# A change to a kernel

A Trainium2 kernel in raw Bass. Each change is traced through the code before it is run; then its result is given, and at the end why.

## The inputs

From the reference program:

~~~python
kernel_name = 'mk_sandwich_d4_jaxref_r8_c25b3a'
~~~

The reference program's inputs, by name, type and shape:

~~~text
L0_attn_x: float32 [1, 2048, 128]
L0_attn_ln1_w: float32 [128]
L0_attn_ln1_b: float32 [128]
L0_attn_ln2_w: float32 [128]
L0_attn_ln2_b: float32 [128]
L0_attn_time_decay: float32 [128]
L0_attn_time_first: float32 [128]
L0_attn_tmk: float32 [128]
L0_attn_tmv: float32 [128]
L0_attn_tmr: float32 [128]
L0_attn_att_kw: float32 [128, 128]
L0_attn_att_vw: float32 [128, 128]
L0_attn_att_rw: float32 [128, 128]
L0_attn_att_ow: float32 [128, 128]
L0_attn_f_tmk: float32 [128]
L0_attn_f_tmr: float32 [128]
L0_attn_f_kw: float32 [512, 128]
L0_attn_f_rw: float32 [128, 128]
L0_attn_f_vw: float32 [128, 512]
L0_ffn_Win: float32 [128, 64]
L0_ffn_bin_: float32 [64]
L0_ffn_W1: float32 [64, 16]
L0_ffn_b1: float32 [64, 16]
L0_ffn_W2: float32 [64, 16]
L0_ffn_b2: float32 [64]
L0_ffn_Wout: float32 [64, 128]
L0_ffn_bout: float32 [128]
L1_attn_wq: float32 [128, 128]
L1_attn_wk: float32 [128, 128]
L1_attn_wv: float32 [128, 128]
L1_attn_wo: float32 [128, 128]
L1_attn_wg1: float32 [128, 8]
L1_attn_wg2: float32 [8, 128]
L1_attn_norm_w: float32 [128]
L1_ffn_k0: bool [256, 512]
L1_ffn_k1: bool [512, 512]
L1_ffn_k2: bool [512, 128]
L1_ffn_s0: float32 []
L1_ffn_s1: float32 []
L1_ffn_s2: float32 []
L2_attn_in_proj_weight: float32 [3072, 128]
L2_attn_in_proj_bias: float32 [3072]
L2_attn_out_proj_weight: float32 [128, 1024]
L2_attn_out_proj_bias: float32 [128]
L2_ffn_router_w: float32 [64, 128]
L2_ffn_e_bias: float32 [64]
L2_ffn_Wg: float32 [64, 128, 64]
L2_ffn_Wu: float32 [64, 128, 64]
L2_ffn_Wd: float32 [64, 64, 128]
L2_ffn_SWg: float32 [128, 128]
L2_ffn_SWu: float32 [128, 128]
L2_ffn_SWd: float32 [128, 128]
L3_attn_in_proj_w: float32 [512, 128]
L3_attn_conv_w: float32 [256, 1, 4]
L3_attn_conv_b: float32 [256]
L3_attn_x_proj_w: float32 [32, 256]
L3_attn_dt_proj_w: float32 [256, 256]
L3_attn_dt_proj_b: float32 [256]
L3_attn_A_log: float32 [256, 16]
L3_attn_D_param: float32 [256]
L3_attn_out_proj_w: float32 [128, 256]
L3_ffn_gate_w: float32 [16, 128]
L3_ffn_gate_bias: float32 [16]
L3_ffn_w1: float32 [16, 64, 128]
L3_ffn_w2: float32 [16, 128, 64]
L3_ffn_w3: float32 [16, 64, 128]
L3_ffn_ws1: float32 [64, 128]
L3_ffn_ws2: float32 [128, 64]
L3_ffn_ws3: float32 [64, 128]
~~~

## The kernel

This version passes the check below. Parts that the changes do not touch are left out, as marked.

~~~python
from contextlib import ExitStack, contextmanager
import concourse.bass as bass
import numpy as np
from concourse import mybir
P = 128
T = 2048
N = 512
CHUNKS = T // N
TILES = N // P
PAD = 4
LEAD = 3
F32 = mybir.dt.float32
# ... lines 13 to 39 left out
CENTRE_BANKS = (1, 2, 1, 3) + (1, 3) * 4
COMB_BANK = 2
TURNS = [(0, c) for c in range(CHUNKS)] + [(r, c) for half in ((0, 1), (2, 3)) for r in range(1, 5) for c in half]
TURNS += [(5, c) for c in range(CHUNKS)]
SLOTS = (1, 0, 2, 3, 1, 0)
TURNS7 = [(r, c) for half in ((0, 1), (2, 3)) for r in range(9) for c in half]
FIRST7 = 33
TURN7 = 4 * FIRST7
LAST7 = [TURNS7.index((8, c)) for c in range(CHUNKS)]
HALF_LOADED = (None, "row_loaded0", "row_loaded1", "row_loaded2", "row_loaded3")
TURN_BANKS = (2, 3, 6, 7)
ROWS_BEFORE = (512, 512, 64, 64)
ROOTS5 = [("post", 0), ("post", 1), ("post", 2), ("pre", 0), ("post", 3), ("pre", 1), ("pre", 2), ("pre", 3)]
SETUP = {name: i + 1 for order in (("bias_bank", "nam_wc_bank", "nam_bias_bank", "wo_bank", "wg_bank", "mo_bank"),
                                   ("bias_ready", "nam_wc", "nam_bias", "mo_ready"),
                                   ("zeroed", "rest_ready", "decay_negated", "nam_setup", "wo_read", "setup2",
                                    "f_setup")) for i, name in enumerate(order)}
FR_BANKS = (0, 1, 2, 5)
FK_BANKS = (4, 3)
FV_BANK, NAM_S_BANK, CENTRE_BANK = 0, 1, 7
ROOT_BANKS = (5, 6)
NAM_BANKS = (2, 3, 4, 0)
Q_BANKS = (7, 1)
BIG = 1e30
C_BANK = 5
DA_BANKS = (2, 3, 6)
# ... lines 66 to 72 stand in the diff
    [("kw", 128), ("vw", 128), ("rw", 128), ("ow", 128), ("frw", 128), ("fkw", 512), ("fvw", 512),
     ("vec", 12)],
    [("win", 128), ("wout", 128), ("w1", 8), ("b1", 8), ("w2", 8), ("bin", 1), ("b2", 1), ("bout", 1)],
    [("wq", 128), ("wk", 128), ("wv", 1024), ("wg1", 8), ("wg2", 128), ("wo", 128), ("norm_w", 1),
     ("head_sum", 1024), ("head_mean", 128)],
    [("s", 3)],
    [("wv", 1024), ("wo", 1024), ("bv", 8), ("bo", 1)],
    [("router", 64), ("bias", 64), ("before", 64)],
    [("wx", 256), ("conv", 8), ("wz", 256), ("wbc", 192), ("wdt", 512), ("wout", 256),
     ("conv_b", 2), ("dt_b", 2), ("a_log", 32), ("d", 2)],
    [("router", 16), ("bias", 16), ("before", 64)],
]
AT = []
for _cols in LAYOUT:
    _at, _o = {}, 0
    for _name, _w in _cols:
        _at[_name] = (_o, _o + _w)
        _o += _w
    AT.append(_at)
WIDTH = [sum(w for _, w in cols) for cols in LAYOUT]
PAIR = 3 * 128
DERIVED = 1024
ARENA = [4 * 1024, 4 * 1024]
def cols(c, off=0, n=N):
    return bass.ds(c * N + off, n) if not isinstance(c, int) else slice(c * N + off, c * N + off + n)
class Chain:
# ... lines 99 to 103 left out
    def wait(self, but=0):
# ... lines 105 to 156 left out
def sandwich(nc, x, out, weights, bools, moe0, moe1, consts, selectors, rope):
    ctx = ExitStack()
    with ctx:
        def sb(name, shape, dt=F32):
            return ctx.enter_context(nc.sbuf_tensor(name, shape, dt))
        names = """w_loaded bools_loaded tables_loaded consts_loaded x_loaded pair_loaded0 pair_loaded1
# ... lines 163 to 172 left out
            za_ready dt_bank dt_ready dl_ready du_ready bc_bank bc_step exp_clipped bcp_ready b_copied
            cb_bank da_ready db_ready hs_done hc_ready hc_pool c_loaded0 c_loaded1 sum_done carry_saved x_parts dut_bank x_bank
            x_hi_ready x_split gu_hi_ready gu_split d_hi_ready d_split hh_ready hl_ready sc_copied qr_ready
            a1_split a2_split yg_ready sum_ready back_ready setup_bank setup_read setup_done c_read comb_in
# ... lines 177 to 198 left out
        ps = ctx.enter_context(nc.psum_tensor("ps", [P, 8, N], F32))
        ident, centring, averaging = (const[:, i * 128:(i + 1) * 128] for i in range(3))
        sel_bc = sel
        def W(layer, name, a=0, b=None):
            lo, hi = AT[layer][name]
            return arena[layer % 2][:, lo + a:(hi if b is None else lo + b)]
# ... lines 205 to 208 left out
        def turned(a, n_experts):
            per_bank = N // n_experts
            at = (a % per_bank) * n_experts
            return ps[:, 4 + a // per_bank, at:at + n_experts]
# ... lines 213 to 267 left out
        w7_hi = [parts[:, home, at * PAIR:(at + 1) * PAIR] for home, at in split7]
        w7_lo = [parts[:, home, (at + 1) * PAIR:(at + 2) * PAIR] for home, at in split7]
# ... lines 270 to 296 left out
        def decays(step, i):
            return inflow(step)[:, i, :] if step in BY_PE else flow_bank(step, i)
        def flow(step, i):
            return flow_bank(step, i) if step in BY_PE else inflow(step)[:, i, :]
# ... lines 301 to 304 left out
        def du_turned(c, a, i):
            at = c % 2 * 1024 + a * 2 * P + i * P
            return g[:, 8, at:at + P]
        def b_diag(step):
            use = BY_PE.index(step) % 2
# ... lines 310 to 317 left out
        def c_copy(step):
            k = BY_POOL.index(step) % 2
            return sq[:, k * N:(k + 1) * N]
        def by_pool(step):
            return sum(k <= step for k in BY_POOL)
        def by_dve(step):
            return step + 1 - by_pool(step)
        def by_pe(step):
            return sum(k <= step for k in BY_PE)
# ... lines 327 to 330 left out
        def diag_parts(step):
            return 3 + 5 * (step // 16) + BY_PE.index(step) % 3 + 1
        block = ctx.enter_context(nc.Block())
        @block.sync
        def _(sp):
# ... lines 336 to 341 left out
            for layer in range(LAYERS):
# ... lines 343 to 348 left out
                if layer == 5:
                    sp.wait_ge(s["setup_done"], SETUP["f_setup"])
# ... lines 351 to 364 left out
                if layer == 4:
                    sp.dma_start(sel[:, :, :], selectors[:, 0:32, :]).then_inc(s["tables_loaded"], 16)
                if layer == 2:
                    sp.dma_start(g[:, 10:12, 0:T], rope[:, :, :]).then_inc(s["tables_loaded"], 16)
                if layer == 6:
# ... lines 370 to 372 left out
                    def load_c(k):
                        step = BY_POOL[k]
# ... lines 375 to 380 left out
                    for step in range(STEPS):
# ... lines 382 to 388 left out
                        if step not in BY_PE:
# ... lines 390 to 394 left out
                        if step - 6 in BY_POOL[:-2]:
                            load_c(by_pool(step - 6) + 1)
                if layer == 7:
# ... lines 398 to 402 left out
                    for half in range(2):
# ... lines 404 to 407 left out
                        for r in range(1, 9):
# ... lines 409 to 413 left out
                            if use == 3:
                                sp.wait_ge(s["hs_done"], 2 * STEPS)
                            for j in range(2):
                                row = 64 + 2 * (r - 1) + j
                                sp.dma_start(coef7[use % 4][64 * j:64 * j + 64, :],
                                             coef_dram[row:row + 1, 2 * half * N:2 * (half + 1) * N]
# ... lines 420 to 423 left out
                if layer == 5:
# ... lines 425 to 439 left out
                    def load_half(r, half):
                        for j in range(2):
                            row = 2 * (r - 1) + j
                            sp.dma_start(coef_half(r)[64 * j:64 * j + 64, :],
                                         coef_dram[row:row + 1, 2 * half * N:2 * (half + 1) * N].to_broadcast([64, 2 * N]))\
# ... lines 445 to 483 left out
        def _(pe):
            def mm(o, lhsT, rhs, start=True, stop=True, **kw):
                return nc.tensor.matmul(o, lhsT, rhs, start=start, stop=stop, **kw)
            def centre(base, src, bank, ready="y_ready"):
                for c in range(CHUNKS):
                    pe.wait_ge(s[ready], base + c + 1)
                    mm(ps[:, bank + c, :], centring, src(c)).then_inc(s["centred"], 1)
# ... lines 491 to 521 left out
            mm(ps[:, 7, 1:2], W(0, "rw"), W(0, "vec", 1, 2)).then_inc(s["setup_bank"], 1)
            pe.wait_ge(s["w_loaded"], 32)
            mm(ps[:, 7, 256:257], W(1, "wout")[0:64], W(1, "b2")[0:64]).then_inc(s["setup_bank"], 1)
# ... lines 525 to 534 left out
            pe.wait_ge(s["setup_done"], SETUP["rest_ready"])
            pe.wait_ge(s["mixed_ready"], 1)
            k_of(0)
            for c in range(CHUNKS):
# ... lines 539 to 541 left out
                if c == CHUNKS - 1:
                    pe.wait_ge(s["setup_read"], SETUP["bias_ready"])
                    pe.wait_ge(s["setup_read"], SETUP["nam_wc"])
# ... lines 545 to 551 left out
            def ln2_centre(c):
                pe.wait_ge(s["x1_ready"], c + 1)
                mm(ps[:, 4 + c, :], centring, G(5, c)).then_inc(s["centred"], 1)
# ... lines 555 to 590 left out
            def centre0(c):
# ... lines 592 to 594 left out
                mm(ps[:, CENTRE_BANK, :], centring, y[:, cols(c)]).then_inc(s["centred"], 1)
# ... lines 596 to 601 left out
            def nam_s(c):
                pe.wait_ge(s["h_of1"], c + 1)
                if c == 0:
                    pe.wait_ge(s["setup_read"], SETUP["nam_bias"])
# ... lines 606 to 608 left out
            def nam(c, first, end):
                if c == 0:
                    pe.wait_ge(s["setup_done"], SETUP["nam_setup"])
                if c == 1:
                    pe.wait_ge(s["relu_ready"], 4 * CHUNKS)
                if c == 3 and first == 0:
                    pe.wait_ge(s["fv_used"], CHUNKS)
                    pe.wait_ge(s["setup_done"], SETUP["setup2"])
# ... lines 617 to 637 left out
            def weights_of_2():
                pe.wait_ge(s["fv_used"], CHUNKS)
                mm(ps[:, NAM_BANKS[3], 0:128], W(2, "wo"), centring)
                nc.tensor.transpose(ps[0:8, NAM_BANKS[3], 128:256], W(2, "wg1"), ident).then_inc(s["setup_bank"], 1)
            def weights_of_gate():
                pe.wait_ge(s["setup_done"], SETUP["wo_read"])
                mm(ps[:, NAM_BANKS[3], 256:384], wg1_t[0:8], W(2, "wg2")[0:8]).then_inc(s["setup_bank"], 1)
# ... lines 645 to 654 left out
            mm(ps[:, NAM_S_BANK, 0:1], centring, nam_bias_of).then_inc(s["setup_bank"], 1)
# ... lines 656 to 790 left out
            def comb_centred():
                pe.wait_ge(s["comb_ready"], 1)
                mm(ps[:, COMB_BANK, 256:384], comb_t, centring)
                mm(ps[:, COMB_BANK, 384:385], centring, comb_sum).then_inc(s["comb_bank"], 1)
# ... lines 795 to 895 left out
            def experts(layer, n_experts, pairs, order, r0):
                pe.wait_ge(s["x_ready"], x_at(layer) + CHUNKS)
                pe.wait_ge(s["x_split"], CHUNKS * (order + 2))
                def product(o, slot, at, hi, lo, start=True, stop=True):
                    hi_w, lo_w = w_hi[slot][:, at:at + 128], w_lo[slot][:, at:at + 128]
# ... lines 901 to 924 left out
                def coef_turn(half):
# ... lines 926 to 928 left out
                    for c in (2 * half, 2 * half + 1):
                        for a in range(TILES):
                            at = (c * TILES + a) * n_experts
                            last = nc.tensor.transpose(ps[0:n_experts, TURN_BANKS[c], a * P:(a + 1) * P],
                                                       y[:, at:at + n_experts], ident)
# ... lines 934 to 971 left out
            def centre5(c):
                pe.wait_ge(s["y_ready"], y_before(5) + c + 1)
                mm(ps[:, c, :], centring, y[:, cols(c)]).then_inc(s["centred"], 1)
# ... lines 975 to 986 left out
            pe.wait_ge(s["w_loaded"], 7 * 16)
            var5("post", 2)
            var5("pre", 0)
            var5("post", 3)
            var5("pre", 1)
            xs(0)
            var5("pre", 2)
            xs(1)
            var5("pre", 3)
            xs(2)
            xs(3)
            for c in range(CHUNKS):
                pe.wait_ge(s["xs_ready"], 2 * c + 2)
                for i in range(2):
                    mm(ps[:, 4 * i + c, :], W(6, "wz", i * 128, i * 128 + 128), H(c)).then_inc(s["in_bank"], 1)
            for c in range(CHUNKS):
                pe.wait_ge(s["za_ready"], 4 * c + 4)
                for k in range(2):
                    last = mm(ps[0:96, c, :], W(6, "wbc", k * 96, k * 96 + 96), G(k, c), k == 0, k == 1)
                last.then_inc(s["bc_bank"], 1)
                for i in (1, 0):
                    if i == 0:
                        pe.wait_ge(s["b_copied"], c + 1)
                    for k in range(2):
                        last = mm(ps[:, 4 * i + c, :],
# ... lines 1012 to 1024 stand in the diff
                        at = 256 + (c * TILES + a) * 16
                        last = mm(ps[:, 0, at:at + 16], bc_whole[:, c * N + a * P:c * N + (a + 1) * P], ident[0:96, 0:16])
                last.then_inc(s["dut_bank"], 1)
            def du_into(bank, c, half):
                for a in (2 * half, 2 * half + 1):
                    for i in range(2):
                        at = (a % 2 * 2 + i) * P
# ... lines 1032 to 1037 stand in the diff
                    pe.wait_ge(s["x_ready"], x_at(7) + c - 1)
                if half:
                    pe.wait_ge(s["x_parts"], turned_parts(c, 1))
                du_into(4, c, half)
            def inflow_by_pe(step):
                c = step // 16
                pe.wait_ge(s["x_parts"], diag_parts(step))
                for i in range(2):
                    pe.wait_ge(s["hs_done"], 2 * step + i - 2)
                    for a in range(TILES):
                        last = mm(flow(step, i)[:, a * P:(a + 1) * P], du_turned(c, a, i),
                                  b_diag(step)[:, a * P:(a + 1) * P])
                    last.then_inc(s["x_bank"], 1)
            def spread_c(step):
                if step % 16 == 0:
                    pe.wait_ge(s["bcp_ready"], step // 16 + 1)
                if step:
                    pe.wait_ge(s["hc_ready"], by_dve(step) - 1)
                mm(ps[:, C_BANK, :], row(step % 16 + 16), bc_rows[:, cols(step // 16)]).then_inc(s["cb_bank"], 1)
            def sum_n(step):
                if step % 16 == 0:
                    at_least(pe, s["yg_ready"], step // 16)
                if step % 16 in D_STEPS:
                    i = D_STEPS.index(step % 16)
                    mm(ps[:, i, :], diag_d[:, i, :], G(i, step // 16), False, False, skip_group_check=True)
                if step in BY_POOL:
                    pe.wait_ge(s["hc_pool"], by_pool(step))
                else:
                    pe.wait_ge(s["hc_ready"], by_dve(step))
                for i in range(2):
                    last = mm(ps[:, i, :], ident, with_c(step)[:, i, :], step % 16 == 0, step % 16 == 15,
# ... lines 1069 to 1078 stand in the diff
                if c:
                    pe.wait_ge(s["x_ready"], x_at(7) + c)
                if c < 3:
                    pe.wait_ge(s["x_parts"], turned_parts(min(c + 1, 3), 2))
                for k in range(2):
                    last = mm(centred7(c), wout_centred[:, k * 128:k * 128 + 128], G(2 + k, c), k == 0, k == 1)
                last.then_inc(s["centred"], 1)
            def post6_var(c):
                pe.wait_ge(s["sq_act"], post6_count(ACT_SQUARES.index("post6"), c))
                if 0 < c < 3:
                    pe.wait_ge(s["sc_clipped"], 2 + c)
                mm(variance7(c), averaging, squares7).then_inc(s["var_ready"], 1)
            def pre7_var(c):
                pe.wait_ge(s["sq_act"], pre7_count(ACT_SQUARES.index("post6"), c))
                mm(variance7(c), averaging, squares7).then_inc(s["var_ready"], 1)
            def router7(c):
                h(7, c)
                for a in range(TILES):
                    last = mm(variance7(c)[:, 16 * a:16 * a + 16], normed[:, c * N + a * P:c * N + (a + 1) * P],
                              W(7, "router"))
                last.then_inc(s["sc_bank"], 1)
            def coef_turned7(c):
                bank = ps[:, c, :]
                pe.wait_ge(s["coef_ready"], 3 + c // 2)
                if c < 2:
                    pe.wait_ge(s["yg_ready"], CHUNKS)
                else:
                    pe.wait_ge(s["sc_clipped"], 6)
                for a in range(TILES):
                    at = (c % 2 * TILES + a) * 16
                    last = nc.tensor.transpose(bank[0:16, a * P:(a + 1) * P], coef_out7(c // 2)[:, at:at + 16], ident)
                last.then_inc(s["ct_bank"], 1)
            pe.wait_ge(s["w_loaded"], 16 * LAYERS)
            for step in range(STEPS):
                c, n = step // 16 - 1, step % 16
                if step + 1 in BY_PE:
                    inflow_by_pe(step + 1)
                if step - 3 in BY_POOL:
                    sum_n(step - 3)
                if step >= 2 and step - 2 not in BY_POOL:
# ... lines 1119 to 1128 stand in the diff
                    if n == 13 and c < 2:
# ... lines 1130 to 1137 stand in the diff
                mm(o, hi_w, lo, False, False, skip_group_check=True)
                return mm(o, lo_w, hi, False, stop, skip_group_check=True)
            def gate_up7(n):
                r, c = TURNS7[n]
                gb, ub = (4, 5) if n % 2 == 0 else (7, 6)
                pe.wait_ge(s["gu_split"], FIRST7 + r + 1)
                pe.wait_ge(s["x_split"], CHUNKS * 2 + c + 1)
                if n == 0:
                    pe.wait_ge(s["x_ready"], x_at(7) + 3)
                    pe.wait_ge(s["hc_ready"], by_dve(STEPS - 1))
                elif n == 1:
                    pe.wait_ge(s["sc_clipped"], 5)
                    pe.wait_ge(s["hs_done"], 2 * STEPS)
                elif n < 4:
                    pe.wait_ge(s["hid_ready"], TURN7 + n - 1)
                else:
                    pe.wait_ge(s["sg_ready"], TURN7 + n - 1)
                product7(ps[:, gb, :], r, 0, x7_hi[:, cols(c)], x7_lo[:, cols(c)]).then_inc(s["g_bank"], 1)
                if n >= 2:
                    pe.wait_ge(s["hid_ready"], TURN7 + n - 1)
                product7(ps[:, ub, :], r, 128, x7_hi[:, cols(c)], x7_lo[:, cols(c)]).then_inc(s["u_bank"], 1)
            def down7(n):
                r, c = TURNS7[n]
                pe.wait_ge(s["hl_ready"], TURN7 + n + 1)
                if r == 0:
                    pe.wait_ge(s["ct_ready"], CHUNKS + 2 * (c // 2 + 1))
                product7(ps[:, c, :], r, 256, hid_hi[:, cols(n % 4)], hid_lo[:, cols(n % 4)], r == 0, r == 8)\
                    .then_inc(s["e_done"], 1)
            def centre7(c):
                pe.wait_ge(s["y_ready"], y_before(7) + c + 1)
                mm(ps[:, c, :], centring, y[:, cols(c)]).then_inc(s["centred"], 1)
            def post7_var(c):
                pe.wait_ge(s["sq_act"], CHUNKS * (ACT_SQUARES.index("post6") + 2) + c + 1)
                if c == 0:
                    pe.wait_ge(s["sg_ready"], TURN7 + len(TURNS7))
                    pe.wait_ge(s["hid_ready"], TURN7 + len(TURNS7))
                mm(ps[:, 4 + c, :], averaging, sq[:, cols(c)]).then_inc(s["var_ready"], 1)
            sum_n(STEPS - 2)
            sum_n(STEPS - 1)
            gate_up7(0)
            out_of(3)
            router7(2)
            post6_var(3)
            gate_up7(1)
# ... lines 1182 to 1192 stand in the diff
                    coef_turned7(2)
                    coef_turned7(3)
                if n == 24:
                    centre7(0)
                    centre7(1)
            down7(33)
            down7(34)
            post7_var(0)
            down7(35)
            post7_var(1)
            centre7(2)
            centre7(3)
            post7_var(2)
            post7_var(3)
            for c in range(CHUNKS):
                pe.wait_ge(s["sum_ready"], c + 1)
                for a in range(TILES):
                    last = nc.tensor.transpose(ps[:, 4 + c, a * P:(a + 1) * P],
                                               normed[:, c * N + a * P:c * N + (a + 1) * P], ident)
                last.then_inc(s["raw_ready"], 1)
        @block.scalar
        def _(act):
            chain = Chain(act, s["act_chain"])
            def f(o, i, func, **kw):
                return nc.scalar.activation(o, i, func, **kw)
            def use_log_exp():
# ... lines 1219 to 1237 left out
            act.wait_ge(s["setup_done"], SETUP["zeroed"])
            for c in range(CHUNKS):
                act.wait_ge(s["raw_ready"], c + 1)
                f(y[:, cols(c)], ps[:, c, :], ACT.Copy).then_inc(s["y_ready"], 1)
            act.wait_ge(s["w_loaded"], 16)
            f(small[:, 15:16], W(0, "vec", 10, 11), ACT.Exp).then_inc(s["decay_ready"], 1)
            act.wait_ge(s["setup_done"], SETUP["rest_ready"])
            for w, k in (("kw", 4), ("vw", 5), ("rw", 6)):
                f(now_w[w], W(0, w), ACT.Copy, scale=W(0, "vec", k, k + 1))
                last = f(last_w[w], W(0, w), ACT.Copy, scale=rest_of[w])
# ... lines 1248 to 1250 left out
            act.wait_ge(s["setup_bank"], SETUP["bias_bank"])
            f(v_bias, ps[:, 7, 0:1], ACT.Copy)
            f(r_bias, ps[:, 7, 1:2], ACT.Copy).then_inc(s["setup_read"], 1)
            act.wait_ge(s["setup_bank"], SETUP["nam_wc_bank"])
            f(nam_bias_of, ps[:, 7, 256:257], ACT.Identity, bias=W(1, "bout")).then_inc(s["setup_read"], 1)
            act.wait_ge(s["setup_done"], SETUP["decay_negated"])
# ... lines 1257 to 1320 left out
            def copy_k(c):
                act.wait_ge(s["k_bank2"], c + 1)
                f(G(0, c), ps[:, NAM_BANKS[c], :], ACT.Copy).then_inc(s["k2_ready"], 1)
# ... lines 1324 to 1348 left out
            act.wait_ge(s["setup_bank"], SETUP["nam_bias_bank"])
            f(nam_bout, ps[:, NAM_S_BANK, 0:1], ACT.Copy).then_inc(s["setup_read"], 1)
# ... lines 1351 to 1429 left out
            def input_hi(layer, c):
                act.wait_ge(s["h_ready"], h_count(layer, c))
                f(x_hi[:, cols(c)], H(c), ACT.Copy).then_inc(s["x_hi_ready"], 1)
# ... lines 1433 to 1446 left out
            def signs1():
                act.wait_ge(s["setup_done"], SETUP["f_setup"])
# ... lines 1449 to 1454 left out
            def signs0():
                f(sign0, tmp[:, 0:512], ACT.Copy, scale=sign_of[:, 0:1]).then_inc(s["signed"], 1)
# ... lines 1457 to 1461 left out
            def comb_turned():
                act.wait_ge(s["comb_bank"], 1)
                f(comb_t, ps[:, COMB_BANK, 0:128], ACT.Copy)
                f(comb_sum, ps[:, COMB_BANK, 128:129], ACT.Identity, bias=W(4, "bo")).then_inc(s["comb_ready"], 1)
            def comb_copied():
                act.wait_ge(s["comb_bank"], 2)
                f(comb, ps[:, COMB_BANK, 256:384], ACT.Copy)
                f(comb_bias, ps[:, COMB_BANK, 384:385], ACT.Copy).then_inc(s["comb_ready"], 1)
            def gate_up_hi(r, slot, loaded):
                act.wait_ge(s[f"pair_loaded{slot}"], loaded)
                at_least(act, s["u_bank"], 4 * r - 4)
                f(w_hi[slot][:, 0:256], pair_w[slot][:, 0:256], ACT.Copy).then_inc(s["gu_hi_ready"], 1)
            def down_hi(r, slot):
                at_least(act, s["e_done"], 4 * r - 4)
                f(w_hi[slot][:, 256:384], pair_w[slot][:, 256:384], ACT.Copy).then_inc(s["d_hi_ready"], 1)
            def gate_up_hi_early(r, used):
# ... lines 1478 to 1482 left out
                f(w_hi[SLOTS[r]][:, 0:256], pair_w[k][:, 0:256], ACT.Copy).then_inc(s["gu_hi_ready"], 1)
            def down_hi_early(r, used):
                at_least(act, s["e_done"], used)
                f(w_hi[SLOTS[r]][:, 256:384], pair_w[1 - r % 2][:, 256:384], ACT.Copy).then_inc(s["d_hi_ready"], 1)
# ... lines 1487 to 1493 left out
            for k in range(3, 8 * CHUNKS, 4):
# ... lines 1495 to 1497 left out
                f(v_copy(k), ps[:, v_bank(k), :], ACT.Copy).then_inc(s["v_copied"], 1)
# ... lines 1499 to 1595 left out
            def experts(layer, n_experts, pairs, order, r0):
# ... lines 1597 to 1602 left out
                def hidden_hi(n, c):
                    act.wait_ge(s["hid_ready"], n + 1)
                    at_least(act, s["e_done"], n - 3)
                    f(hid_hi[:, cols(c)], g[:, 6, (c % 2) * N:(c % 2 + 1) * N], ACT.Copy).then_inc(s["hh_ready"], 1)
# ... lines 1607 to 1615 left out
                def coef_copied(c, bank):
                    act.wait_ge(s["ct_bank"], CHUNKS * order + c + 1)
                    f(coef_rows[0:n_experts, cols(c)], ps[0:n_experts, bank, :], ACT.Copy).then_inc(s["ct_ready"], 1)
# ... lines 1619 to 1658 left out
            def y_copy5(c):
                act.wait_ge(s["e_done"], CHUNKS * 32 + c + 1)
                f(y[:, cols(c)], ps[:, c, :], ACT.Copy).then_inc(s["y_ready"], 1)
# ... lines 1662 to 1687 left out
            def xs_copied(c):
                for i in range(2):
                    act.wait_ge(s["in_bank"], 2 * c + i + 1)
                    f(g[:, 8 + i, cols(c, LEAD)], ps[:, 4 * i + c, :], ACT.Copy).then_inc(s["xs_ready"], 1)
# ... lines 1692 to 1697 left out
            def bc_copied(c):
                act.wait_ge(s["bc_bank"], c + 1)
                f(bc_whole[:, cols(c)], ps[0:96, c, :], ACT.Copy).then_inc(s["b_copied"], 1)
# ... lines 1701 to 1703 left out
                    f(G(2 + i, c), ps[:, 4 * i + c, :], ACT.Silu).then_inc(s["za_ready"], 1)
                if c >= 2:
                    bc_copied(c - 2)
                for i in range(2):
                    act.wait_ge(s["conv_ready"], 2 * c + i + 1)
                    f(G(i, c), G(4 + i, c), ACT.Silu, bias=W(6, "conv_b", i, i + 1)).then_inc(s["za_ready"], 1)
            use_log_exp()
            for c in range(CHUNKS):
                if c < 2:
                    bc_copied(2 + c)
                for i in (1, 0):
                    act.wait_ge(s["exp_clipped"], 2 * c + 2 - i)
                    chain(f(G(8 + i, c), G(8 + i, c), ACT.Exp))
                    chain.wait()
                    f(G(8 + i, c), G(8 + i, c), ACT.Ln, bias=one).then_inc(s["dt_ready"], 1)
            act.wait_ge(s["dl_ready"], 2 * CHUNKS)
            act.wait_ge(s["a_ready"], 3)
            def state_step(step):
                c, n = step // 16, step % 16
                for i in range(2):
                    if step in BY_PE:
                        act.wait_ge(s["hs_done"], 2 * step - 6)
                    elif 2 * step + i >= 3:
                        act.wait_ge(s["hs_done"], 2 * step + i - 2)
                    f(decays(step, i), G(4 + i, c), ACT.Exp,
                      scale=neg_a[:, n + 16 * i:n + 16 * i + 1]).then_inc(s["da_ready"], 1)
# ... lines 1730 to 1736 stand in the diff
                    act.wait_ge(s["x_bank"], 2 * (by_pe(step) - 2))
                for a in range(TILES):
                    at = (step // 16 * TILES + a) * 16 + step % 16
                    last = f(b_diag(step)[:, a * P:(a + 1) * P], ident, ACT.Copy, scale=b_by_token[:, at:at + 1])
                last.then_inc(s["x_parts"], 1)
            def save_carry(step):
                n = step % 16
                act.wait_ge(s["hs_done"], 2 * step + 2)
                f(carried[:, :, n:n + 1], states(step % 4)[:, :, N - 1:N], ACT.Copy).then_inc(s["carry_saved"], 1)
            def post6_square(c):
                act.wait_ge(s["centred"], CHUNKS * 7 + c + 1)
                f(squares7, centred7(c), ACT.Square).then_inc(s["sq_act"], 1)
            def post6_root(c):
                act.wait_ge(s["var_ready"], post6_count(NORM["post6"], c))
                if c:
                    act.wait_ge(s["rstd_ready"], pre7_count(NORM["post6"], c - 1))
                chain(f(roots7, variance7(c), ACT.Ln, bias=eps5))
                chain.wait()
                f(roots7, roots7, ACT.Exp, scale=-0.5).then_inc(s["rstd_ready"], 1)
            def pre7_square(c):
                act.wait_ge(s["x_ready"], x_at(7) + c + 1)
                f(squares7, resid[:, cols(c)], ACT.Square).then_inc(s["sq_act"], 1)
            def pre7_root(c):
                act.wait_ge(s["var_ready"], pre7_count(NORM["post6"], c))
                chain(f(roots7, variance7(c), ACT.Ln, bias=eps5))
                chain.wait()
                f(variance7(c), roots7, ACT.Exp, scale=-0.5).then_inc(s["rstd_ready"], 1)
            def input7_hi(c):
                act.wait_ge(s["h_ready"], h_count(7, c))
                act.wait_ge(s["sum_done"], 16 * c + 16)
                f(x7_hi[:, cols(c)], H(c), ACT.Copy).then_inc(s["x_hi_ready"], 1)
# ... lines 1768 to 1775 left out
            def coef_copied7(c):
                act.wait_ge(s["ct_bank"], CHUNKS + c + 1)
                f(coef_rows7[:, cols(c)], ps[0:16, c, :], ACT.Copy).then_inc(s["ct_ready"], 1)
            def weights7_hi(r):
# ... lines 1780 to 1788 left out
                f(w7_hi[r], staged[r], ACT.Copy).then_inc(s["gu_hi_ready"], 1)
# ... lines 1790 to 1793 left out
            def sigmoid_of(n):
                act.wait_ge(s["exp_clipped"], 2 * CHUNKS + n + 1)
                chain(f(silu7(n), silu7(n), ACT.Exp, scale=-1.0))
                chain.wait()
                chain(f(silu7(n), silu7(n), ACT.Ln, bias=one))
                chain.wait()
                f(silu7(n), silu7(n), ACT.Exp, scale=-1.0).then_inc(s["sg_ready"], 1)
            def hidden_hi(n):
                act.wait_ge(s["hid_ready"], TURN7 + n + 1)
                if n >= 4:
                    act.wait_ge(s["e_done"], TURN7 + n - 3)
                else:
                    act.wait_ge(s["hs_done"], 2 * STEPS)
                f(hid_hi[:, cols(n % 4)], hidden7(n), ACT.Copy).then_inc(s["hh_ready"], 1)
            def y_copy(c):
                act.wait_ge(s["e_done"], TURN7 + LAST7[c] + 1)
                f(y[:, cols(c)], ps[:, c, :], ACT.Copy).then_inc(s["y_ready"], 1)
            def post7_square(c):
                act.wait_ge(s["centred"], CHUNKS * 8 + c + 1)
                f(sq[:, cols(c)], ps[:, c, :], ACT.Square).then_inc(s["sq_act"], 1)
            def post7_root(c):
                act.wait_ge(s["var_ready"], NORM["post7"] * CHUNKS + c + 1)
                chain(f(rstd[:, cols(c)], ps[:, 4 + c, :], ACT.Ln, bias=eps5))
                chain.wait()
                f(rstd[:, cols(c)], rstd[:, cols(c)], ACT.Exp, scale=-0.5).then_inc(s["rstd_ready"], 1)
            for step in range(STEPS):
# ... lines 1820 to 1830 stand in the diff
                if step + 3 in BY_PE:
                    diag_of_b(step + 3)
                if n == 13 and c < 2:
                    du_copied(c + 2, 0)
                if n == 1 and 0 <= c < 3:
                    du_copied(c + 1, 1)
                if c >= 0:
                    if n == 6:
                        post6_square(c)
                    if n == 8:
                        post6_root(c)
                    if n == 10:
                        pre7_square(c)
                    if n == 12:
                        pre7_root(c)
                    if n == 14 and c < 2:
                        input7_hi(c)
                if step == 50:
                    sigmoid7(0)
                if step == 60:
                    weights7_hi(0)
                if step == 62:
                    weights7_hi(1)
            weights7_hi(2)
            input7_hi(2)
# ... lines 1856 to 1867 stand in the diff
                    silu(n)
                if n >= 2:
                    hidden_hi(n - 1)
                if n % 2 == 1 and n < 12:
                    weights7_hi(n // 2 + 3)
                if n == 4:
                    input7_hi(3)
                if n == 15:
                    coef_copied7(2)
                    coef_copied7(3)
                if n == 22:
                    y_copy(0)
                    y_copy(1)
                if n == 26:
                    post7_square(0)
                    post7_square(1)
            hidden_hi(35)
            use_log_exp()
            y_copy(2)
            post7_root(0)
            y_copy(3)
            post7_square(2)
            post7_root(1)
            post7_square(3)
            post7_root(2)
            post7_root(3)
            for c in range(CHUNKS):
                act.wait_ge(s["raw_ready"], CHUNKS + c + 1)
                f(tmp[:, cols(c)], ps[:, 4 + c, :], ACT.Copy).then_inc(s["back_ready"], 1)
        @block.gpsimd
        def _(pool):
# ... lines 1899 to 1924 left out
            def rotate_q(c):
                pool.wait_ge(s["tables_loaded"], 16)
# ... lines 1927 to 2013 left out
            for layer in range(2, LAYERS):
# ... lines 2015 to 2063 left out
                if layer == 6:
# ... lines 2065 to 2090 left out
                    def b_times_du(step):
                        if step % 16 == 0:
                            pool.wait_ge(s["du_ready"], step // 16 + 1)
                        if step == 2:
                            pool.wait_ge(s["dl_ready"], 2 * CHUNKS)
# ... lines 2096 to 2113 left out
                    for step in range(STEPS):
                        if step in BY_POOL:
# ... lines 2116 to 2134 left out
        def _(dve):
# ... lines 2136 to 2184 left out
            def running_max(c):
# ... lines 2186 to 2188 left out
                else:
                    dve.wait_ge(s["setup_done"], SETUP["decay_negated"])
                v.tensor_tensor_scan(G(8, c, 1), w_decay.to_broadcast([P, N]), ps[:, c, :],
                                     g[:, 8, cols(c, 0, 1)], ALU.add, ALU.max).then_inc(s["pp_ready"], 1)
            def average(c):
                dve.wait_ge(s["eb_ready"], c + 1)
                dve.wait_ge(s["v_bank"], c + 1)
                dve.wait_ge(s["setup_read"], SETUP["bias_ready"])
# ... lines 2197 to 2233 left out
            chain(v.tensor_reduce(nam_row_mean, W(1, "wout"), AX_X, ALU.add))
# ... lines 2235 to 2237 left out
            chain(v.tensor_scalar(nam_wout_centred, W(1, "wout"), nam_row_mean, None, ALU.subtract))
# ... lines 2239 to 2295 left out
            def rotate_k(c):
                dve.wait_ge(s["tables_loaded"], 16)
# ... lines 2298 to 2341 left out
            dve.wait_ge(s["setup_bank"], SETUP["wo_bank"])
# ... lines 2343 to 2349 left out
            dve.wait_ge(s["setup_bank"], SETUP["wg_bank"])
# ... lines 2351 to 2420 left out
            def lo_of(home, bank, k, done):
                at = slice(k * N, (k + 1) * N)
                v.scalar_tensor_tensor(home[1][:, at], bank, 0.0, home[0][:, at].bitcast(F32),
# ... lines 2424 to 2601 left out
            def glu_early(n):
                r, c = TURNS[n]
                half, at = c // 2, c % 2 * N
                loaded = (HALF_LOADED[r], 32 * (half + 1)) if c % 2 == 0 else None
                glu(n, n % 2, coef_half(r)[:, at:at + N], loaded)
# ... lines 2607 to 2723 left out
            def deltas(c):
                for i in (1, 0):
                    dve.wait_ge(s["dt_ready"], 2 * c + 2 - i)
                    v.scalar_tensor_tensor(G(4 + i, c), ps[:, 4 * i + c, :], W(6, "dt_b", i, i + 1), G(8 + i, c),
                                           ALU.add, ALU.max).then_inc(s["dl_ready"], 1)
            def delta_times_x(c):
                dve.wait_ge(s["dl_ready"], 2 * c + 2)
                tt(g[:, 6:8, cols(c)], g[:, 4:6, cols(c)], g[:, 0:2, cols(c)]).then_inc(s["du_ready"], 1)
# ... lines 2732 to 2741 left out
            def scan(step):
                n = step % 16
                if step not in BY_PE:
                    dve.wait_ge(s["db_ready"], of_rows(step))
                if step >= 4:
                    dve.wait_ge(s["carry_saved"], step - 3)
                    if step - 4 in BY_POOL:
                        dve.wait_ge(s["hc_pool"], by_pool(step - 4))
                for i in range(2):
                    dve.wait_ge(s["da_ready"], 2 * step + i + 1)
                    if step in BY_PE:
# ... lines 2753 to 2766 left out
            def add_back6(c):
                dve.wait_ge(s["rstd_ready"], post6_count(NORM["post6"], c))
                chain(tt(centred7(c), centred7(c), roots7))
                chain.wait()
                tt(R(c), R(c), centred7(c), ALU.add).then_inc(s["x_ready"], 1)
# ... lines 2772 to 2774 left out
            def glu7(n):
                r, c = TURNS7[n]
                prod = ps[:, 5 + n % 2, :]
                dve.wait_ge(s["sg_ready"], TURN7 + n + 1)
                dve.wait_ge(s["u_bank"], TURN7 + n + 1)
                if n >= 2:
                    dve.wait_ge(s["hl_ready"], TURN7 + n - 1)
                if n < 2:
                    chain(tt(silu7(n), silu7(n), ps[:, 4 if n == 0 else 7, :]))
                    chain.wait()
                if r == 0:
                    tt(hidden7(n), silu7(n), prod).then_inc(s["hid_ready"], 1)
                    return
                tt(prod, silu7(n), prod).then_inc(s["t_ready"], 1)
                use = 8 * (c // 2) + r - 1
                if c % 2 == 0:
                    dve.wait_ge(s[f"row_loaded{use % 4}"], ROWS_BEFORE[use % 4] + B_LOADED + 32 * (use // 4 + 1))
                dve.wait_ge(s["t_ready"], TURN7 - CHUNKS + n - 2 * (c // 2) - 1)
                tt(hidden7(n), prod, coef7[use % 4][:, c % 2 * N:(c % 2 + 1) * N]).then_inc(s["hid_ready"], 1)
            def clip_gate7(n):
                dve.wait_ge(s["g_bank"], TURN7 + n + 1)
                v.tensor_scalar(silu7(n), ps[:, 4 if n == 0 else 7, :], -80.0, None, ALU.max).then_inc(s["exp_clipped"], 1)
            scan(0)
            for k in range(STEPS):
                c, n = k // 16 - 1, k % 16
                if c >= 0:
                    if n == 3:
                        gate(c)
                    if n == 8:
                        add_back6(c)
                    if n == 12 and c < 2:
                        h_back7(c)
                    if n == 14 and c < 2:
                        clip7(c)
                if k in (2, 6, 10):
                    delta_times_x(k // 4 + 1)
                if k + 1 < STEPS:
                    scan(k + 1)
                if k not in BY_POOL:
                    times_c(k)
            h_back7(2)
            group_scores7(0)
            gate(CHUNKS - 1)
            clip_gate7(0)
            group_order7(0)
# ... lines 2820 to 2831 stand in the diff
                if n == 1:
                    group_scores7(1)
                if n == 3:
                    group_order7(1)
                if n == 5:
                    kept7(1)
                if n == 8:
                    chosen7(1)
            for c in range(CHUNKS):
                dve.wait_ge(s["rstd_ready"], NORM["post7"] * CHUNKS + c + 1)
                chain(tt(ps[:, c, :], ps[:, c, :], rstd[:, cols(c)]))
                chain.wait()
                dve.wait_ge(s["mean_added"], c + 1)
                tt(normed[:, cols(c)], ps[:, c, :], mean0[:, cols(c)], ALU.add).then_inc(s["sum_ready"], 1)
def kernel(**inputs):
    import ml_dtypes
    import numpy as _np
    import concourse.bacc as _bacc
    from concourse import mybir as _mybir
    from concourse.bass_utils import run_bass_kernel_spmd as _run
    a = {k: _np.asarray(v) for k, v in inputs.items()}
    def L(layer, name):
        return a[f"L{layer // 2}_{'attn' if layer % 2 == 0 else 'ffn'}_{name}"]
    def tiled(m):
        return m.reshape(-1, P, m.shape[1]).transpose(1, 0, 2).reshape(P, -1)
    def col(v):
# ... lines 2858 to 2876 left out
    packed = [
# ... lines 2878 to 2882 left out
        dict(win=_np.concatenate([L(1, "Win")] * 2, 1), wout=twice(L(1, "Wout")), w1=halves(L(1, "W1")),
# ... lines 2884 to 2894 left out
        dict(wx=L(6, "in_proj_w")[:256].T, conv=tiled(L(6, "conv_w")[:, 0, :]),
             wz=L(6, "in_proj_w")[256:].T,
             wbc=tiled(_np.concatenate([L(6, "x_proj_w").T] * 3, 1)),
             wdt=tiled(L(6, "dt_proj_w").T), wout=L(6, "out_proj_w"), conv_b=col(L(6, "conv_b")),
# ... lines 2899 to 2909 left out
        E, Hn, I = gate.shape
# ... lines 2911 to 2947 left out
~~~

## The check

Each version is built for the chip and then run in the instruction-level simulator with its race detector on. The run must end, and the outputs must be finite and agree with the reference within bounds. A version can fail by a data race, a semaphore race, a deadlock, NaN or inf, wrong values, a read of memory that it has not written, or a refusal by the build. The simulator fills memory that was never written with NaN and refuses most reads of bytes that still belong to an earlier tile.

## Change 1, to the kernel above

~~~diff
--- before.py
+++ after.py
@@ -66,7 +66,7 @@
 STEPS = 16 * CHUNKS
 D_STEPS = (7, 11)
 BY_POOL = [s for s in range(STEPS - 1) if s % 2 == 1]
-BY_PE = [s for s in range(STEPS) if s % 16 in (6, 10, 14)]
+BY_PE = [s for s in range(STEPS) if s % 16 in (8, 10, 14)]
 B_ROWS = [s for s in range(STEPS) if s not in BY_PE]
 B_LOADED = 16 * len(B_ROWS) // 4
 LAYOUT = [
@@ -1012,13 +1012,6 @@
                                   W(6, "wdt", k * 256 + i * 128, k * 256 + i * 128 + 128), G(k, c),
                                   k == 0, k == 1)
                     last.then_inc(s["dt_bank"], 1)
-            pe.wait_ge(s["dl_ready"], 2 * CHUNKS)
-            for k in range(2):
-                last = mm(ps[:, 0, k * 128:k * 128 + 128], W(6, "wout", k * 128, k * 128 + 128), centring)
-            last.then_inc(s["setup_bank"], 1)
-            pe.wait_ge(s["tables_loaded"], 32)
-            def row(n):
-                return sel_bc[:, n, :]
             def b_turned():
                 for c in range(CHUNKS):
                     for a in range(TILES):
@@ -1032,6 +1025,18 @@
                         last = nc.tensor.transpose(ps[:, bank, at:at + P], g[:, 6 + i, c * N + a * P:c * N + (a + 1) * P],
                                                    ident)
                 last.then_inc(s["dut_bank"], 1)
+            pe.wait_ge(s["dl_ready"], 2)
+            b_turned()
+            pe.wait_ge(s["du_ready"], 1)
+            du_into(4, 0, 0)
+            du_into(1, 0, 1)
+            pe.wait_ge(s["dl_ready"], 2 * CHUNKS)
+            for k in range(2):
+                last = mm(ps[:, 0, k * 128:k * 128 + 128], W(6, "wout", k * 128, k * 128 + 128), centring)
+            last.then_inc(s["setup_bank"], 1)
+            pe.wait_ge(s["tables_loaded"], 32)
+            def row(n):
+                return sel_bc[:, n, :]
             def du_turn(c, half):
                 pe.wait_ge(s["du_ready"], c + 1)
                 if c >= 2:
@@ -1069,10 +1074,6 @@
                               skip_group_check=True)
                 last.then_inc(s["sum_done"], 1)
             spread_c(0)
-            b_turned()
-            pe.wait_ge(s["du_ready"], 1)
-            du_into(4, 0, 0)
-            du_into(7, 0, 1)
             pe.wait_ge(s["setup_read"], SETUP["mo_ready"])
             def out_of(c):
                 pe.wait_ge(s["yg_ready"], c + 1)
@@ -1119,10 +1120,12 @@
                     sum_n(step - 2)
                 if step == STEPS - 2:
                     sum_n(step - 1)
+                if step + 1 < STEPS and step + 1 not in BY_POOL:
+                    spread_c(step + 1)
                 if c >= 0 and step < STEPS:
                     if n == 3:
                         out_of(c)
-                    if n == 6:
+                    if n == 7:
                         post6_var(c)
                     if n == 10:
                         pre7_var(c)
@@ -1130,8 +1133,6 @@
                         router7(c)
                 if c < 2 and n in (11, 15):
                     du_turn(c + 2, n // 15)
-                if step + 1 < STEPS and step + 1 not in BY_POOL:
-                    spread_c(step + 1)
             def product7(o, r, at, hi, lo, start=True, stop=True):
                 hi_w, lo_w = w7_hi[r][:, at:at + 128], w7_lo[r][:, at:at + 128]
                 mm(o, hi_w, hi, start, False, skip_group_check=True)
@@ -1182,11 +1183,9 @@
             coef_turned7(0)
             coef_turned7(1)
             pre7_var(3)
-            gate_up7(2)
             router7(3)
             for n in range(2, len(TURNS7)):
-                if n > 2:
-                    gate_up7(n)
+                gate_up7(n)
                 if n >= 3:
                     down7(n - 3)
                 if n == 14:
@@ -1730,7 +1729,7 @@
             def du_copied(c, half):
                 act.wait_ge(s["dut_bank"], 2 * c + half + 2)
                 at = c % 2 * 1024 + half * N
-                f(g[:, 8, at:at + N], ps[:, 7 if (c, half) == (0, 1) else 4, :], ACT.Copy).then_inc(s["x_parts"], 1)
+                f(g[:, 8, at:at + N], ps[:, 1 if (c, half) == (0, 1) else 4, :], ACT.Copy).then_inc(s["x_parts"], 1)
             def diag_of_b(step):
                 act.wait_ge(s["x_parts"], 1)
                 if by_pe(step) > 2:
@@ -1820,11 +1819,11 @@
                 c, n = step // 16 - 1, step % 16
                 state_step(step)
                 if step == 1:
+                    act.wait_ge(s["setup_bank"], SETUP["mo_bank"])
                     act.wait_ge(s["dut_bank"], 1)
                     f(b_by_token, ps[:, 0, 256:512], ACT.Copy).then_inc(s["x_parts"], 1)
                     du_copied(0, 0)
                     du_copied(0, 1)
-                    act.wait_ge(s["setup_bank"], SETUP["mo_bank"])
                     f(wout_centred, ps[:, 0, 0:256], ACT.Copy).then_inc(s["setup_read"], 1)
                 if step >= 2:
                     save_carry(step - 2)
@@ -1856,12 +1855,12 @@
             sigmoid_of(0)
             post6_square(3)
             post6_root(3)
-            sigmoid_of(1)
+            pre7_square(3)
             coef_copied7(0)
             coef_copied7(1)
-            pre7_square(3)
+            pre7_root(3)
+            sigmoid_of(1)
             hidden_hi(0)
-            pre7_root(3)
             sigmoid7(1)
             for n in range(len(TURNS7)):
                 if n >= 2:
@@ -2820,12 +2819,12 @@
             clip7(2)
             kept7(0)
             chosen7(0)
+            add_back6(3)
             clip_gate7(1)
             glu7(0)
-            add_back6(3)
-            glu7(1)
             h_back7(3)
             clip7(3)
+            glu7(1)
             for n in range(len(TURNS7)):
                 if n >= 2:
                     glu7(n)
~~~

### Trace

1. Hunks in order.
 - `BY_PE`: residue 6 becomes 8. This reaches `B_ROWS`, `inflow_by_pe`, `diag_of_b`, `x_parts` and `x_bank`.
 - PE setup: `b_turned` (bank 0, columns 256:512), `du_into(4, 0, 0)` and the second `du_into`, now bank 1, move ahead of `dl_ready >= 8` and the `wout` products (bank 0, columns 0:256). Only `dl_ready >= 2` and `du_ready >= 1` guard them.
 - They leave their place after `spread_c(0)`.
 - PE loop: `spread_c(step + 1)` moves before `out_of`, the variances and `du_turn`. `post6_var` moves from n = 6 to n = 7.
 - PE tail: `gate_up7(2)` moves after `router7(3)`.
 - ACT: `du_copied(0, 1)` reads bank 1, and the `mo_bank` wait moves before the `b_by_token` copy.
 - ACT tail: `pre7_square(3)` and `pre7_root(3)` come before `sigmoid_of(1)`.
 - DVE tail: `add_back6(3)`, `h_back7(3)` and `clip7(3)` move earlier.

2. Do the `x_parts` counts still match with residues 8, 10, 14? ACT at step 1 gives 1, 2, 3. Its `if step + 3 in BY_PE` fires at steps 5, 7, 11 and gives 4, 5, 6. `du_copied(1, 0)` at step 13 gives 7, `du_copied(1, 1)` at step 17 gives 8, and the diagonal for step 24, at step 21, gives 9. `diag_parts(8) = 3+0+0+1 = 4`, `diag_parts(14) = 6`, `diag_parts(24) = 3+5+0+1 = 9`. The last chunk has the same order: 56 gives 3+15+0+1 = 19. The counts agree.

3. Are the two `b_diag` slots safe with 8 and 10 only two apart? Indices 0, 1, 2 use slots 0, 1, 0. The diagonal for 14 waits `x_bank >= 2*(3-2) = 2`, which is step 8's product. For 24 (index 3, slot 1) it waits 4, which covers step 10. Each reuse is ordered.

4. Can `inflow_by_pe(8)` stall the ring? PE at step 7 waits `hs_done` 14 and then 15, the first half of scan 7. DVE issues scan 7 at k = 6, needing ACT `state_step(7)` and `spread_c` values from earlier PE iterations. ACT `state_step(8)` waits `hs_done >= 10`. No edge returns to PE iteration 7. The bodies of `inflow` and `flow_bank` are left out, but their printed guards are stated in step numbers, without the residue.

5. `spread_c` ahead of `out_of`: at step 19, `spread_c(20)` waits for `by_dve(20) - 1` products, so `times_c(18)`, which DVE does at k = 18. `gate(0)`, on which `out_of(0)` waits, is k = 19. No cycle follows. At step 23, `spread_c(24)` waits for `times_c(22)`; then `post6_var(0)` waits on ACT's square from step 22. ACT's root is at step 24 and DVE's `add_back6` at k = 24, both later. At step 15, `spread_c(16)` waits for `times_c(14)`, and `du_turn(1, 1)` follows; its copy comes at ACT step 17. This closes too.

6. Setup, bank 0. `deltas` reads bank `4*i + c` with i = 1 first, so `dl_ready >= 2` means banks 4 and 0 have been read for chunk 0. `bc_whole` has all four chunks, since the PE loop waited `b_copied` up to 4 before its last `wdt` products. ACT reads columns 256:512 only after `mo_bank`, so it no longer overlaps the PE write of 0:256 in the same bank; the Trainium skill's PSUM page says such an overlap would be a collision even at disjoint columns. That moved wait is what the early `b_turned` needs. The `wout` products clear written bits, not data, so the finished transposed values survive.

7. Setup, bank 4: chunk 0's read of bank 4 was `dl_ready` 1. `du_into` reads `g[:, 6 + i]`, written by `delta_times_x(0)`, so `du_ready >= 1` orders it. `dut_bank` still runs 1, 2, 3, matching the waits 1, 2 and 3.

8. Setup, bank 1. `deltas(1)` with i = 0 reads `ps[:, 1, :]` and reports `dl_ready` 4. PE has waited for only 2 before `du_into(1, 0, 1)`. Does `du_ready >= 1` imply that read is over? Only if DVE issues `deltas(1)` before `delta_times_x(0)`. Those calls fall in left-out lines. The pool's own wait `dl_ready >= 2*CHUNKS` at step 2, after a `du_ready` wait at step 0, suggests `delta_times_x(0)` precedes at least the last deltas. That fits bank 7 being given up for bank 1, freed earlier. Whether it also precedes `deltas(1)` is not printed. If it did, PE write against DVE read in bank 1 would be a data race. This stays open.

9. Bank 1's later use: `sum_n(0)` writes it with start at PE step 2. Before the loop PE waits `setup_read >= mo_ready`, which ACT raises with the `wout_centred` copy, queued after `du_copied(0, 1)`. ACT is a strict FIFO in the Trainium skill's PSUM page, and the wait formerly protecting bank 0 now covers bank 1 too. ACT at step 1 needs only `hs_done` 1 from `state_step(1)`, and `spread_c(0)` is issued before the PE wait, so no stall arises.

10. Tail, for cycles. PE: `gate_up7(0)`, `out_of(3)`, `router7(2)`, `post6_var(3)`, `gate_up7(1)`, `coef_turned7(0)` and `(1)`, `pre7_var(3)`, `router7(3)`, `gate_up7(2)`. DVE after `chosen7(0)`: `add_back6(3)` needs `post6_root(3)`, which needs `post6_var(3)`. ACT's `pre7_square(3)` then meets `x_ready`; the coefficient copies need `coef_turned7`, which needs `chosen7(0)`; `pre7_root(3)` needs `pre7_var(3)`. DVE's `clip_gate7(1)` and `glu7(0)` need `gate_up7(1)` and `sigmoid_of(0)`, both earlier. `h_back7(3)` needs `pre7_root(3)`; `clip7(3)` needs `router7(3)`, no longer behind `gate_up7(2)`; `glu7(1)` needs `sigmoid_of(1)`, after `pre7_root(3)`. Every edge points backward.

11. Tail buffers. `squares7` is rewritten by `pre7_square(3)` after `post6_root(3)` waited on the variance that read it. `roots7` is rewritten after `add_back6(3)`, through `x_ready`. `gate_up7(2)` writes banks 4 and 5 only after `hid_ready >= TURN7 + 1`, when `glu7(0)` has read both. The orders of `sq_act`, `rstd_ready` and `var_ready` increments are unchanged.

12. Weighing: no printed line yields a certain fault. Counters, banks and engine orders close except bank 1 in step 8, the riskiest new access; it rests on `du_ready >= 1` arriving after `deltas(1)`. The move from 7 to 1, with the `mo_bank` wait reordered, is consistent with that order. The forecast is a pass, with a data race on bank 1 as the main alternative.

Verdict before the run: it passes the check (chance of passing: 66 in 100).

### Result

The version passed the check. It also gave the right result on a Trainium2 chip.

## Why change 1 passed

A near version failed with a data race:

~~~text
PsumBankConflict: PSUM bank conflict (core 0): Activation READ(ps) and the earlier PE WRITE(ps) both use PSUM bank 0, partitions 0-31, and nothing orders them: the earlier instruction is PE instruction #1811 and engine Activation is only synchronized with PE instructions through #1801.
Prior Instruction I-2056 :  PE Matmult out=[dt.float32@ps_set+128:[[4096, 128], [1, 128]]] in=[dt.float32@const_set+128:[[384, 128], [1, 128]], dt.float32@arena0_set+1352:[[4096, 128], [1, 128]]] start_tensor_calc=True stop_tensor_calc=True tile_size=(128, 128) tile_position=(0, 0)  update:S[setup_bank]++1
[cut]
~~~

From that version to this one:

~~~diff
--- before.py
+++ after.py
@@ -1820,9 +1820,9 @@
                 state_step(step)
                 if step == 1:
+                    act.wait_ge(s["setup_bank"], SETUP["mo_bank"])
                     act.wait_ge(s["dut_bank"], 1)
                     f(b_by_token, ps[:, 0, 256:512], ACT.Copy).then_inc(s["x_parts"], 1)
                     du_copied(0, 0)
                     du_copied(0, 1)
-                    act.wait_ge(s["setup_bank"], SETUP["mo_bank"])
                     f(wout_centred, ps[:, 0, 0:256], ACT.Copy).then_inc(s["setup_read"], 1)
                 if step >= 2:
~~~

The tightest place is PSUM bank 0. `b_turned()` fills columns 256:512, and the `wout` products fill columns 0:256 of the same bank. Before the change the products came first on PE and `b_turned` ran later, so ACT's `act.wait_ge(s["dut_bank"], 1)` also covered the products. The Trainium skill's TensorE page says matmuls complete in program order. The change puts `b_turned` ahead of the products, so `dut_bank` 1 no longer says anything about them.

The line that keeps it right is `act.wait_ge(s["setup_bank"], SETUP["mo_bank"])`, moved above the `b_by_token` copy. The near version keeps it below the copies. Its message names the pair's PE side: I-2056 updates `setup_bank` and writes `ps`, which matches the second `wout` product. ACT was synchronized only through #1801, before #1811. The ACT read is the `b_by_token` copy: the printed part of the message names no ACT instruction, but of the three copies that the moved wait newly covers, that one alone reads bank 0.

The rule comes from the message and from the skill's PSUM page: two engines on one bank and quadrant must be ordered, even at disjoint columns. The changed version ran correctly on the chip; no chip run of the near version is shown.

The trace in hindsight. The forecast was right. Step 6 decided it: it named the `mo_bank` wait as "what the early `b_turned` needs" and gave the disjoint-column collision as the reason, which the near version's message confirms. Step 8 rested on left-out lines: whether `deltas(1)`, whose second half raises `dl_ready` to 4, comes before `delta_times_x(0)`. The clean race check settles that bank 1 is ordered, though by a line not printed. Step 4 leaned on the unprinted bodies of `inflow` and `flow_bank`, and the pass leaves no fault there. The alternative data race in step 12 is not in the passing version.

To carry over. When producers that share a PSUM bank and quadrant are reordered on one engine, check that each reader still waits for every write to that bank and quadrant issued before its read may run, because a wait on one product's semaphore does not cover what that engine issues after it.
